# A change to a kernel

A Trainium2 kernel in raw Bass. Each change is traced through the code before it is run; then its result is given, and at the end why.

## The inputs

From the reference program:

~~~python
kernel_name = 'mk_gnn_preln_d4_gnn_r16_1c521f'
~~~

The reference program's inputs, by name, type and shape:

~~~text
x: float32 [3125, 256]
src: int32 [103125]
dst: int32 [103125]
edge_attr_18: float32 [103125, 18]
edge_attr_64: float32 [103125, 64]
edge_type_8: int32 [103125]
edge_weight: float32 [103125]
L0_gnn_Wqkv: float32 [256, 512]
L0_gnn_bqkv: float32 [512]
L0_gnn_Wk_rpe: float32 [18, 128]
L0_gnn_bk_rpe: float32 [128]
L0_gnn_Wq_rpe: float32 [18, 128]
L0_gnn_bq_rpe: float32 [128]
L1_gnn_Wq: float32 [256, 256]
L1_gnn_bq: float32 [256]
L1_gnn_Wk: float32 [256, 256]
L1_gnn_bk: float32 [256]
L1_gnn_Wv: float32 [256, 256]
L1_gnn_bv: float32 [256]
L1_gnn_We: float32 [64, 32]
L1_gnn_be: float32 [32]
L1_gnn_Wo: float32 [256, 256]
L1_gnn_bo: float32 [256]
L1_gnn_ln1_g: float32 [256]
L1_gnn_ln1_b: float32 [256]
L1_gnn_ln2_g: float32 [256]
L1_gnn_ln2_b: float32 [256]
L1_gnn_W1: float32 [256, 1024]
L1_gnn_b1: float32 [1024]
L1_gnn_W2: float32 [1024, 256]
L1_gnn_b2: float32 [256]
L1_gnn_alpha: float32 [1]
L1_gnn_beta: float32 [1]
L2_gnn_weight: float32 [8, 256, 256]
L2_gnn_gamma: float32 [256]
L2_gnn_beta: float32 [256]
L3_gnn_W: float32 [256, 256]
L3_gnn_attn_l: float32 [4, 64]
L3_gnn_attn_r: float32 [4, 64]
L3_gnn_bias: float32 [256]
~~~

## The kernel

This version passes the check below. Parts that the changes do not touch are left out, as marked.

~~~python
from contextlib import ExitStack, contextmanager
import concourse.bass as bass
from concourse import mybir
F32 = mybir.dt.float32
BF16 = mybir.dt.bfloat16
I32 = mybir.dt.int32
ALU = mybir.AluOpType
ACT = mybir.ActivationFunctionType
AX_X = mybir.AxisListType.X
P = 128
N, DIM, E = 3125, 256, 103125
BN = P - 2
# ... lines 13 to 15 left out
G = 8
DUOS = G // 2
TI = 808
ISTEPS = TI // G
# ... lines 20 to 55 left out
            def sbuf(name, shape, dt=F32):
                return ctx.enter_context(nc.sbuf_tensor(f"{label}_{name}", shape, dt))
            @staticmethod
            def sem(name):
                s = nc.alloc_semaphore(f"{label}_{name}")
                sems.append(s)
                return s
# ... lines 63 to 70 left out
def repeated(eng, count):
    return range(count)
def build_constants(pool, C, made):
# ... lines 74 to 80 left out
    link(pool.iota(C.iota_i[:], pattern=[[1, P]], base=0, channel_multiplier=0))
    marks["iota"] = link(pool.tensor_copy(C.iota[:], C.iota_i[:]))
# ... lines 83 to 101 left out
    link(pool.tensor_copy(C.iota_b[:], C.iota[:]))
    for odd in range(2):
        link(pool.tensor_copy(C.columns[:, odd, :], C.iota[:]))
    for i in range(2):
        link(pool.memset(C.columns[:, 1, BN + i:BN + i + 1], float(BN + 1 - i)))
    link(pool.iota(C.iota_i[:, 0:1], pattern=[[0, 1]], base=0, channel_multiplier=-1))
# ... lines 108 to 111 left out
def make_digits(eng, K, lo_i, hi_i, done, link):
# ... lines 113 to 115 left out
    eng.tensor_copy(K.hi_b[:], hi_i[:])
    link(eng.tensor_copy(K.lo_b[:], lo_i[:]))
def make_codes(eng, K, lo_i, hi_i, done, link):
    eng.tensor_scalar(K.seg[:], K.key[:], 1.0, None, ALU.add)
    link(eng.scalar_tensor_tensor(out=lo_i[:], in0=hi_i[:], scalar=float(P), in1=lo_i[:], op0=ALU.mult, op1=ALU.add))
    link(eng.tensor_scalar(lo_i[:], lo_i[:], float(127 * P), float(1 << 16), ALU.add, ALU.mult))
    eng.tensor_copy(K.code, lo_i[:].bitcast(F32)).then_inc(done, 1)
def load_heads(sp, O, landed):
    seg_word = O.rec[0:EP].rearrange("(t q) w -> q t w", q=P)[:, :, O.words["seg"]]
    whole = (TB - 1) * P
    sp.dma_start(O.seg_head[:, 0:TB - 1], seg_word[0, 0:whole].rearrange("(k p) -> p k", p=P)).then_inc(landed, 16)
    sp.dma_start(O.seg_head[0:TLAST, TB - 1:TB], seg_word[0, whole:T].rearrange("(t o) -> t o", o=1)).then_inc(landed, 16)
    sp.dma_start(O.seg_prev[1:P, 0:1], seg_word[P - 1, 0:P - 1].rearrange("(t o) -> t o", o=1)).then_inc(landed, 16)
    sp.dma_start(O.seg_prev[:, 1:TB - 1], seg_word[P - 1, P - 1:whole - 1].rearrange("(k p) -> p k", p=P)).then_inc(landed, 16)
    sp.dma_start(O.seg_prev[0:TLAST, TB - 1:TB], seg_word[P - 1, whole - 1:T - 1].rearrange("(t o) -> t o", o=1)).then_inc(landed, 16)
def store_conts(sp, O, stored):
    sp.dma_start(O.conts.rearrange("(k p) -> p k", p=P), O.cont_key[:]).then_inc(stored, 16)
def load_conts(sp, O, landed):
    sp.dma_start(O.cont_all[:], O.conts.rearrange("(o t) -> o t", o=1).to_broadcast([P, TB * P])).then_inc(landed, 16)
def make_conts(dve, O, step):
    dve.tensor_tensor(O.seg_prev[:], O.seg_prev[:], O.seg_head[:], ALU.is_equal).then_inc(step, 1)
    dve.wait_ge(step, 1)
    dve.tensor_tensor(O.cont_key[:], O.seg_prev[:], O.seg_head[:], ALU.mult).then_inc(step, 1)
class EdgeKeys:
    def __init__(self, order, key, other):
        self.order, self.key, self.other = order, key, other
def sort_all(nc, C, A, x, by_src, by_dst, projected, kv0, q0, acc0, w_attr, attr_weights):
    ps = C.psum
    ROUND = 4
    ROUNDS = ISTEPS // ROUND
    LAYOUT, SPARE, TABLE = 7, 1, 6
    FILLS = 22
    PAIRS_OF_ROUNDS = ISTEPS // (2 * ROUND)
    LAST_ROUND = ISTEPS - PAIRS_OF_ROUNDS * 2 * ROUND
    H = projected.shape[1]
    FA = A["edge_attr_64"].shape[1]
    HALF = G // 2
    KV = kv0.shape[1]
    QW = q0.shape[2]
    QSCALE = 8 ** -0.5
    def at(j, b):
        return lambda k, o: j * (ROUND * k) + (b * k + o)
    def turn_of(j, b):
        return j * (ROUND // 2) + b // 2
    def opening(j, b, n):
        return isinstance(j, int) and j * ROUND + b < n
    def steps(eng, body):
        for j in repeated(eng, ROUNDS):
            for b in range(ROUND):
                body(j, b, (j, b + 1) if b + 1 < ROUND else (j + 1, 0), False)
        body(ROUNDS, 0, None, True)
    def fill_blank(eng, order, part, parts):
        each = -(-STEPS // parts)
        first, end = part * each, min(part * each + each, STEPS)
        eng.dma_start(order.rec[0:EP].rearrange("(s p c) w -> p s (c w)", p=P, c=G)[:, first:end],
                      order.blank[:].rearrange("p c w -> p (c w)").unsqueeze(1).to_broadcast([P, end - first, G * order.width])
                      ).then_inc(order.blanked, 16)
    def rows_main(dram):
        return dram[0:MAIN * P, :].rearrange("(p j) a -> p j a", j=MAIN)
    def rows_rest(dram):
        return dram[MAIN * P:MAIN * P + RCOL * P, :].rearrange("(g p) a -> p g a", p=P)
    with phase(nc, "sort") as ph:
        src_i, dst_i, type_i = (ph.sbuf(name, [P, TI], I32) for name in ("src_i", "dst_i", "type_i"))
        weight = ph.sbuf("weight", [P, TI])
        rel_i = ph.sbuf("rel_i", [P, TI], I32)
# ... lines 181 to 186 stand in the diff
            K.code = codes[:, i, :]
            K.hi_b, K.lo_b = ph.sbuf(f"{name}_hi", [P, TI], BF16), ph.sbuf(f"{name}_lo", [P, TI], BF16)
            K.seg = ph.sbuf(f"{name}_seg", [P, TI])
            K.rec = ph.sbuf(f"{name}_rec", [P, ROUND, G, K.order.width])
            K.pos_i = ph.sbuf(f"{name}_pos_i", [P, ROUND, G], I32)
        hot_hi = ph.sbuf("hot_hi", [P, 2, HALF, P, 2], BF16)
        hot_lo = ph.sbuf("hot_lo", [P, 2, HALF, P, 2], BF16)
        hot_hi_t = ph.sbuf("hot_hi_t", [P, 2, G, P])
        hist = ph.sbuf("hist", [NB, P])
        cum = ph.sbuf("cum", [NB, P])
        full_i = ph.sbuf("full_i", [NB, 2], I32)
        room = ph.sbuf("room", [NB, 1])
        before_row = ph.sbuf("before_row", [NB, 1])
        end_row = ph.sbuf("end_row", [NB, 1])
        duo_i = ph.sbuf("duo_i", [NB, T // 2], I32)
        duo_f = ph.sbuf("duo_f", [NB, T // 2])
        behind = ph.sbuf("behind", [NB, T // 2])
        duo_at = ph.sbuf("duo_at", [1, T // 2])
        duo_hi = ph.sbuf("duo_hi", [1, STEPS])
        duo_lo = ph.sbuf("duo_lo", [1, STEPS])
        starts = ph.sbuf("starts", [NB, P])
        table = ph.sbuf("table", [P, 2, P])
        junk = ph.sbuf("junk", [P, G, 3 * P], BF16)
        earlier = ph.sbuf("earlier", [P, 2, P], BF16)
        base = ph.sbuf("base", [P, 2, G])
        rank = ph.sbuf("rank", [P, 2, G])
        key_cur = ph.sbuf("key_cur", [P, 2, G])
        code_cur = ph.sbuf("code_cur", [P, 2, G], BF16)
        next_hi = ph.sbuf("next_hi", [P, 2, HALF, NB, 2], BF16)
        next_lo = ph.sbuf("next_lo", [P, 2, HALF, P, 2], BF16)
        space = acc0[:].rearrange("p b w -> p (b w)").bitcast(BF16)
        of_hi, of_lo = 2 * ROUND * HALF * NB * 2, 2 * ROUND * HALF * P * 2
        round_hi = space[:, 0:of_hi].rearrange("p (r b m n i) -> p r b m n i", r=2, b=ROUND, m=HALF, n=NB)
        round_lo = space[:, of_hi:of_hi + of_lo].rearrange("p (r b m n i) -> p r b m n i", r=2, b=ROUND, m=HALF, n=P)
        iota_twice = ph.sbuf("iota_twice", [P, P, 2], BF16)
        feat = ph.sbuf("feat", [P, ROUND, G, FA])
        feat_t = ph.sbuf("feat_t", [P, 2, HALF, P])
        feat_out = ph.sbuf("feat_out", [P, 2, G, H])
        duo_w = ph.sbuf("duo_w", [P, 2 * H])
        stats = ph.sbuf("stats", [P, 6])
        moments = ph.sbuf("moments", [P, 2])
        root = ph.sbuf("root", [P, 3])
        shift = ph.sbuf("shift", [P, 1])
        cur = ph.sbuf("cur", [P, DIM])
        cur_t = ph.sbuf("cur_t", [P, 2, P])
        qkv_w = ph.sbuf("qkv_w", [P, 2, QW + KV])
        qkv_b = ph.sbuf("qkv_b", [P, QW + KV])
        kv_row = ph.sbuf("kv_row", [P, KV])
        loads = [(src_i, A["src"]), (dst_i, A["dst"]), (type_i, A["edge_type_8"]), (weight, A["edge_weight"])]
        PARTS = 3
        padded = ph.sem("padded")
        made = ph.sem("made")
        duo_made = ph.sem("duo_made")
        duo_cleared = ph.sem("duo_cleared")
        attr_cleared = ph.sem("attr_cleared")
        x_cleared = ph.sem("x_cleared")
        set_up = ph.sem("set_up")
        x_in = ph.sem("x_in")
        duo_in = ph.sem("duo_in")
        attr_in = ph.sem("attr_in")
        loaded = [ph.sem(f"loaded{k}") for k in range(4)]
        weights_in = ph.sem("weights_in")
        dve_step = ph.sem("dve_step")
        pool_step = ph.sem("pool_step")
        coded = [ph.sem(f"coded{k}") for k in range(2)]
        rel_made = ph.sem("rel_made")
        dve_made, pool_made = [0], [0]
        def link(dve, ins):
            dve_made[0] += 1
            ins.then_inc(dve_step, 1)
            dve.wait_ge(dve_step, dve_made[0])
        def pool_link(pool, ins):
            pool_made[0] += 1
            ins.then_inc(pool_step, 1)
# ... lines 261 to 266 stand in the diff
        feat_turned = ph.sem("feat_turned")
        feat_taken = ph.sem("feat_taken")
        feat_made = ph.sem("feat_made")
        feat_staged = ph.sem("feat_staged")
        feat_stored = [ph.sem(f"feat_stored{b}") for b in range(2)]
        feat_dram = A["edge_attr_64"]
# ... lines 273 to 278 stand in the diff
        def lay_out(dve, counts, done):
            dve.wait_ge(sums, 4 * done + 1)
            link(dve, dve.tensor_copy(hist[:], counts))
            link(dve, dve.tensor_tensor_scan(cum[:], C.ones[0:NB, :], hist[:], 0.0, ALU.mult, ALU.add))
            link(dve, dve.tensor_scalar(full_i[:, 0:1], cum[:, P - 1:P], float(DUO - 1), None, ALU.add))
            link(dve, dve.tensor_scalar(full_i[:, 1:2], full_i[:, 0:1], 8, None, ALU.arith_shift_right))
            dve.tensor_scalar(room[:], full_i[:, 1:2], float(DUO), None, ALU.mult).then_inc(starts_ready, 1)
            dve.wait_ge(starts_ready, 3 * done + 1)
            dve.wait_ge(sums, 4 * done + 2)
            link(dve, dve.tensor_copy(before_row[:], ps[0:NB, LAYOUT, 500:501]))
            dve.scalar_tensor_tensor(out=starts[:], in0=cum[:], scalar=before_row[:], in1=hist[:],
                                     op0=ALU.add, op1=ALU.subtract).then_inc(starts_ready, 1)
            link(dve, dve.tensor_tensor(end_row[:], before_row[:], room[:], ALU.add))
            dve.tensor_scalar(behind[:], duo_f[:], end_row[:], None, ALU.is_ge).then_inc(starts_ready, 1)
        def lay_out_blocks(dve, O, done):
            dve.wait_ge(sums, 4 * done + 4)
            dve.tensor_scalar(O.has_edges[:], ps[:, LAYOUT, 440:440 + NB], 0.0, None, ALU.is_gt)
            link(dve, dve.tensor_scalar(duo_at[:], ps[0:1, LAYOUT, 0:T // 2], float(NB - 1), None, ALU.min))
            duo = duo_at[:].rearrange("o (s m) -> o m s", m=PAIRS)
            link(dve, dve.scalar_tensor_tensor(out=duo_hi[:], in0=duo[:, 3], scalar=32.0, in1=duo[:, 2], op0=ALU.mult, op1=ALU.add))
            link(dve, dve.scalar_tensor_tensor(out=duo_lo[:], in0=duo[:, 1], scalar=32.0, in1=duo[:, 0], op0=ALU.mult, op1=ALU.add))
            dve.scalar_tensor_tensor(out=O.duo_block[:], in0=duo_hi[:], scalar=1024.0, in1=duo_lo[:], op0=ALU.mult, op1=ALU.add)
        def rows_before(pe, done):
            pe.wait_ge(starts_ready, 3 * done + 1)
            pe.matmul(ps[0:NB, LAYOUT, 500:501], C.upper[0:NB, 0:NB], room[:], start=True, stop=True).then_inc(sums, 1)
        def block_sums(pe, done):
            pe.wait_ge(starts_ready, 3 * done + 3)
            pe.transpose(ps[:, LAYOUT, 440:440 + NB], hist[:], C.ident[0:NB, 0:NB]).then_inc(sums, 1)
            pe.matmul(ps[0:1, LAYOUT, 0:T // 2], C.ones[0:NB, 0:1], behind[:], start=True, stop=True).then_inc(sums, 1)
        marks = {}
        class Opening:
            @staticmethod
            def gpsimd(pool):
                for (tile, _), pad in zip(loads, (N, N, 0, 0.0)):
                    pool.memset(tile[:, MAIN + RCOL:TI], pad).then_inc(padded, 1)
                marks.update(build_constants(pool, C, made))
                pool.iota(duo_i[:], pattern=[[DUO, T // 2]], base=0, channel_multiplier=0).then_inc(duo_made, 1)
                pool.memset(duo_w[:], 0.0).then_inc(duo_cleared, 1)
                pool.memset(w_attr[:], 0.0).then_inc(attr_cleared, 1)
                pool.wait_ge(attr_cleared, 1)
                pool.memset(x[96:P], 0.0).then_inc(x_cleared, 1)
                pool.wait_ge(x_cleared, 1)
                pool.memset(x[:, NB - 1, :], 0.0).then_inc(x_cleared, 1)
                pool.memset(hot_hi_t[:], 0.0)
                pool.memset(hot_hi[:], 0.0)
                pool.memset(table[:], 0.0)
                for K in keys_of:
                    pool.memset(K.rec[:], 0.0)
                    pool.memset(K.order.seg_prev[:], 0.0)
                    pool.memset(K.order.seg_head[:], 0.0)
                pool.memset(junk[:, 0, 0:1], 0.0).then_inc(set_up, 1)
            @staticmethod
            def scalar(act):
                act.wait_ge(made, marks["by_src"])
# ... lines 333 to 338 stand in the diff
                    sp.wait_ge(padded, k + 1)
                    sp.dma_start(tile[:, 0:MAIN], dram[0:MAIN * P].rearrange("(p j) -> p j", j=MAIN)).then_inc(loaded[k], 16)
                    with nc.allow_non_contiguous_dma(reason="the last columns hold neighbouring edges in neighbouring partitions"):
                        sp.dma_start(tile[:, MAIN:MAIN + RCOL], dram[MAIN * P:MAIN * P + RCOL * P].rearrange("(g p) -> p g", p=P)
                                     ).then_inc(loaded[k], 16)
                    sp.dma_start(tile[0:RLAST, MAIN + RCOL:MAIN + RCOL + 1],
                                 dram[E - RLAST:E].rearrange("(p o) -> p o", o=1)).then_inc(loaded[k], 16)
                sp.wait_ge(duo_cleared, 1)
                for c in range(2):
                    sp.dma_start(duo_w[c * FA:c * FA + FA, c * H:c * H + H], A["L1_gnn_We"]).then_inc(duo_in, 16)
                sp.wait_ge(attr_cleared, 1)
                for c in range(G // 2):
                    for i, (w, bias) in enumerate(attr_weights):
                        r0 = c * by_src.width
                        cols = slice(i * QW, i * QW + QW)
                        sp.dma_start(w_attr[r0:r0 + by_src.attrs, c % 2, cols], w).then_inc(attr_in, 16)
                        r0 += by_src.words["one"]
                        sp.dma_start(w_attr[r0:r0 + 1, c % 2, cols], bias.rearrange("(o n) -> o n", o=1)).then_inc(attr_in, 16)
                full = (NB - 1) * BN
                sp.wait_ge(x_cleared, 2)
                sp.dma_start(x[0:BN, 0:NB - 1, :], A["x"][0:full].rearrange("(b p) w -> p b w", p=BN)).then_inc(x_in, 16)
                sp.dma_start(x[0:LAST, NB - 1, :], A["x"][full:N]).then_inc(x_in, 16)
                sp.dma_start(qkv_w[:], A["L0_gnn_Wqkv"].rearrange("(k p) n -> p k n", p=P)).then_inc(weights_in, 16)
                sp.dma_start(qkv_b[:], A["L0_gnn_bqkv"].rearrange("(o n) -> o n", o=1).to_broadcast([P, QW + KV])).then_inc(weights_in, 16)
                sp.wait_ge(set_up, 1)
            @staticmethod
            def vector(dve):
                dve.wait_ge(made, marks["iota"])
                dve.tensor_copy(iota_twice[:], bc(C.iota[:], 2))
                dve.memset(earlier[:, 0, :], 1.0)
                dve.wait_ge(made, marks["ones"])
# ... lines 370 to 378 stand in the diff
                            dve.wait_ge(hist_used, j * 2 + r - 1)
                        for b in range(ROUND):
                            ones(j, r, b)
                dve.wait_ge(hist_used, 2 * PAIRS_OF_ROUNDS - 1)
                for b in range(ROUND):
                    ones(PAIRS_OF_ROUNDS, 0, b)
                dve.wait_ge(hist_used, 2 * PAIRS_OF_ROUNDS)
                for b in range(LAST_ROUND - ROUND):
                    ones(PAIRS_OF_ROUNDS, 1, b)
                make_codes(dve, keys_of[0], lo_i, hi_i, coded[0], lambda ins: link(dve, ins))
                dve.wait_ge(duo_made, 1)
                dve.tensor_copy(duo_f[:], duo_i[:])
                dve.wait_ge(set_up, 1)
                one = by_src.words["one"]
                dve.memset(keys_of[0].rec[:, :, :, one:one + 1], 1.0).then_inc(rel_made, 1)
            @staticmethod
            def other_keys(dve):
                dve.wait_ge(loaded[1], 16 * PARTS)
                make_digits(dve, keys_of[1], lo_i, hi_i, coded[1], lambda ins: link(dve, ins))
                make_codes(dve, keys_of[1], lo_i, hi_i, coded[1], lambda ins: link(dve, ins))
                dve.wait_ge(loaded[2], 16 * PARTS)
                dve.scalar_tensor_tensor(out=rel_i[:], in0=src_i[:], scalar=8.0, in1=type_i[:], op0=ALU.mult, op1=ALU.add
                                         ).then_inc(rel_made, 1)
            @staticmethod
            def tensor(pe):
# ... lines 404 to 411 stand in the diff
                                             start=False, stop=False, skip_group_check=True)
# ... lines 413 to 421 stand in the diff
            O, A_, rec = K.order, K.order.attrs, K.rec
            reci = rec[:].bitcast(I32)
            name = O.label
            pos_i = K.pos_i
            hot_ready = ph.sem(f"{name}_hot_ready")
            seg_ready = ph.sem(f"{name}_seg_ready")
            words_ready = ph.sem(f"{name}_words_ready")
            attrs_in = [ph.sem(f"{name}_attrs_in{u}") for u in range(ROUND // 2)]
            turned = ph.sem(f"{name}_turned")
            turned_copied = ph.sem(f"{name}_turned_copied")
            keys_ready = ph.sem(f"{name}_keys_ready")
            ranked = ph.sem(f"{name}_ranked")
            table_ready = ph.sem(f"{name}_table_ready")
            looked_up = ph.sem(f"{name}_looked_up")
            row_used = [ph.sem(f"{name}_row_used{b}") for b in range(2)]
            table_moved = ph.sem(f"{name}_table_moved")
            pos_ready = ph.sem(f"{name}_pos_ready")
            scattered = [ph.sem(f"{name}_scattered{b}") for b in range(ROUND)]
            scatters_begun = ph.sem(f"{name}_scatters_begun")
            words_begun = ph.sem(f"{name}_words_begun")
            loads_begun = ph.sem(f"{name}_loads_begun")
            def sync(sp):
                beside.sync_start(sp)
                def body(j, b, ahead, tail):
                    if tail:
                        sp.wait_ge(scattered[b], j * P)
                        sp.dma_start(rec[:, b, 0:RCOL, 0:A_], rows_rest(attr_dram)).then_inc(attrs_in[0], 16)
                        sp.dma_start(rec[0:RLAST, b, RCOL, 0:A_], attr_dram[E - RLAST:E, :]).then_inc(attrs_in[0], 16)
                    elif b % 2 == 0:
                        sp.wait_ge(scattered[b], j * P)
                        sp.sem_inc(loads_begun, 1)
                        sp.wait_ge(scattered[b + 1], j * P)
                        sp.dma_start(rec[:, b:b + 2, :, 0:A_],
                                     rows_main(attr_dram)[:, bass.ds(at(j, b)(G, 0), 2 * G), :].rearrange("p (s c) a -> p s c a", s=2)
                                     ).then_inc(attrs_in[b // 2], 16)
                    beside.sync(sp, j, b, tail)
                steps(sp, body)
                beside.sync_end(sp)
            def gpsimd(pool):
                pool.wait_ge(O.blanked, 16 * beside.fills)
                def body(j, b, ahead, tail):
                    pool.wait_ge(words_ready, at(j, b)(1, 1))
                    pool.wait_ge(attrs_in[b // 2], j * 16 + (32 if tail else 16))
                    for d in range(PAIRS):
                        pool.wait_ge(pos_ready, at(j, b)(PAIRS, d + 1))
                        pool.sem_inc(scatters_begun, 1)
                        for c in (2 * d, 2 * d + 1):
                            pool.indirect_dma_start(O.rec, bass.IndirectOffsetOnAxis(ap=pos_i[:, b, c:c + 1], axis=0),
                                                    rec[:, b, c, :], None).then_inc(scattered[b], 16)
                steps(pool, body)
            def scalar(act):
                beside.scalar_start(act)
                if prior:
                    act.wait_ge(prior.ranked, 2 * ISTEPS)
                    act.wait_ge(prior.looked_up, G * ISTEPS)
                act.wait_ge(coded[done], 1)
                act.wait_ge(rel_made, done + 1)
                def keys(j, b):
                    u, cols = b % 2, bass.ds(at(j, b)(G, 0), G)
                    act.copy(key_cur[:, u, :], K.code[:, cols])
                    act.copy(code_cur[:, u, :], K.code[:, cols]).then_inc(seg_ready, 1)
                def turn(j, b, h):
                    act.wait_ge(turned, at(j, b)(2, h + 1))
                    act.copy(hot_hi_t[0:NB, b % 2, 4 * h:4 * h + 4, :], ps[0:NB, 0, :].rearrange("k (c e) -> k c e", c=4)
                             ).then_inc(turned_copied, 1)
                def record_words(j, b):
                    cols = bass.ds(at(j, b)(G, 0), G)
                    act.wait_ge(scattered[b], j * P)
                    act.sem_inc(words_begun, 1)
                    for w, src, whole in words:
                        last = act.copy((reci if whole else rec)[:, b, :, O.words[w]], src[:, cols])
# ... lines 493 to 497 left out
                act.copy(table[0:NB, 0, :], starts[:]).then_inc(table_ready, 1)
                record_words(0, 0)
                def body(j, b, ahead, tail):
                    n = at(j, b)
                    for d in range(PAIRS):
                        act.wait_ge(table_moved, n(PAIRS, d + 1))
                        act.wait_ge(looked_up, n(G, 2 * d))
                        act.copy(table[0:NB, (d + 1) % 2, :], ps[0:NB, TABLE, 0:P]).then_inc(table_ready, 1)
# ... lines 506 to 516 left out
            def vector(dve):
                def one_hots(j, b):
                    position_ones(dve, K, hot_hi[:, b % 2, :, 0:NB, :], hot_lo[:, b % 2], bass.ds(at(j, b)(G, 0), G), hot_ready)
# ... lines 520 to 529 left out
                def body(j, b, ahead, tail):
                    n, u = at(j, b), b % 2
                    for h in range(2):
                        dve.wait_ge(keys_ready, n(2, h + 1))
                        for c in range(4 * h, 4 * h + 4):
                            first, mates = (0, P) if c % 2 else (1, 0)
                            end = P * (c % 4) + P
                            last = dve.scalar_tensor_tensor(out=junk[:, c, 0:P + mates].rearrange("p (t e) -> p t e", e=P),
# ... lines 538 to 541 left out
                        for c in range(4 * h, 4 * h + 4):
                            dve.wait_ge(looked_up, n(G, c + 1))
                            dve.scalar_tensor_tensor(out=junk[:, c, 2 * P:3 * P], in0=ps[:, 2 + c % 2, 0:P], scalar=1.0,
# ... lines 545 to 556 left out
            def tensor(pe):
# ... lines 558 to 577 left out
                if prior:
                    pe.wait_ge(prior.ranked, 2 * ISTEPS)
# ... lines 580 to 608 left out
                pe.wait_ge(table_ready, PAIRS * ISTEPS + 1)
# ... lines 610 to 615 left out
        def all_scattered(eng, done_pass):
            for b in range(ROUND):
# ... lines 618 to 620 left out
        class FirstPass:
# ... lines 622 to 629 left out
            def sync(sp, j, b, tail):
                if not opening(j, b, ROUND):
                    sp.wait_ge(feat_turned, at(j, b)(1, 1) - ROUND)
# ... lines 633 to 641 left out
            def vector(dve, j, b, tail):
# ... lines 643 to 645 left out
                position_ones(dve, keys_of[1], next_hi[:, u], next_lo[:, u], bass.ds(at(j, b)(G, 0), G), next_ready)
# ... lines 647 to 653 left out
            def count(pe, u, tiles):
                for c in tiles:
                    last = pe.matmul(ps[0:NB, TABLE, P:2 * P], next_hi[:, u, c // 2, :, c % 2], next_lo[:, u, c // 2, :, c % 2],
                                     start=False, stop=False, skip_group_check=True)
                return last
            @classmethod
            def tensor_count(cls, pe, j, b):
# ... lines 661 to 663 left out
                cls.count(pe, (b + 1) % 2, range(G)).then_inc(next_used, 1)
            @staticmethod
            def multiply(pe, j, b):
                pe.wait_ge(feat_taken, at(j, b)(1, 1))
                for i in range(HALF):
# ... lines 669 to 671 left out
            def tensor(cls, pe, j, b, d, tail):
                if d == 0 and not opening(j, b, 1):
                    cls.multiply(pe, *((j, b - 1) if b else (j - 1, ROUND - 1)))
                if d == 2:
# ... lines 676 to 680 left out
                    for i in range(HALF):
# ... lines 682 to 685 left out
            def tensor_end(cls, pe):
                cls.multiply(pe, ROUNDS, 0)
                pe.wait_ge(next_ready, 2 * ISTEPS)
                cls.count(pe, (ISTEPS + 1) % 2, range(G))
# ... lines 690 to 692 left out
            def scalar_start(act):
                act.wait_ge(set_up, 1)
# ... lines 695 to 697 left out
            def stage(act, j, b):
                act.wait_ge(feat_made, at(j, b)(1, 1))
                act.wait_ge(feat_stored[b % 2], turn_of(j, b) * 16)
                act.copy(feat_out[:, b % 2], ps[:, SPARE, 0:HALF * 2 * H].rearrange("p (c w) -> p c w", c=G)).then_inc(feat_staged, 1)
            @classmethod
            def scalar(cls, act, j, b, d, tail):
                last = None if opening(j, b, 1) else ((j, b - 1) if b else (j - 1, ROUND - 1))
# ... lines 705 to 719 left out
                if d == 3:
                    act.wait_ge(feat_turned, at(j, b)(1, 1))
                    act.copy(feat_t[:, b % 2], ps[:, SPARE, :].rearrange("p (i e) -> p i e", i=HALF)).then_inc(feat_taken, 1)
            @classmethod
            def scalar_end(cls, act):
                cls.stage(act, ROUNDS, 0)
                act.wait_ge(feat_staged, ISTEPS)
# ... lines 727 to 743 left out
        class SecondPass:
            fills = FILLS
            @staticmethod
            def sync_start(sp):
                sp.wait_ge(feat_stored[0], (ISTEPS // 2 + 2) * 16)
                sp.wait_ge(feat_stored[1], ISTEPS // 2 * 16)
# ... lines 750 to 757 left out
            def store(sp, j):
                sp.wait_ge(qkv_staged, j * 2 + 2)
                sp.sem_inc(stores_begun, 1)
                sp.dma_start(kv0[bass.ds(j * BN, BN), :], kv_row[0:BN, :]).then_inc(kv_stored, 16)
            @classmethod
            def sync(cls, sp, j, b, tail):
                if b == 1 and not opening(j, b, ROUND):
# ... lines 765 to 783 left out
            def vector(dve, j, b, tail):
# ... lines 785 to 791 left out
                if b == 0:
# ... lines 793 to 795 left out
                    dve.sem_inc(moments_begun, 1)
# ... lines 797 to 815 left out
            def tensor_start(pe):
                pe.wait_ge(feat_staged, ISTEPS)
# ... lines 818 to 842 left out
            def scalar(act, j, b, d, tail):
# ... lines 844 to 848 left out
                if b == 1 and d == 3:
                    act.wait_ge(shift_ready, j * 2 + 2)
                    act.activation(cur[:], x[:, bass.ds(j, 1), :].rearrange("p o w -> p (o w)"), ACT.Relu,
                                   bias=shift[:], scale=root[:, 2:3]).then_inc(cur_ready, 1)
                if b == 2 and d == 1:
                    act.wait_ge(cur_turned, j + 1)
                    act.copy(cur_t[:], ps[:, SPARE, 0:2 * P].rearrange("p (k e) -> p k e", k=2)).then_inc(cur_copied, 1)
# ... lines 856 to 858 left out
        first = scatter(keys_of[0], A["edge_attr_18"], [("seg", keys_of[0].seg, False), ("lo", keys_of[0].lo_b, False), ("idx", dst_i, True)],
                        FirstPass, ps[0:NB, LAYOUT, 0:P], 0, None)
        second = scatter(keys_of[1], projected, [("seg", keys_of[1].seg, False), ("lo", keys_of[1].lo_b, False), ("idx", src_i, True),
# ... lines 862 to 892 left out
def make_constants(nc, ctx):
    def sb(name, shape, dt=F32):
        return ctx.enter_context(nc.sbuf_tensor(name, shape, dt))
    C = Consts()
    C.psum = ctx.enter_context(nc.psum_tensor("banks", [P, 8, 512], F32))
    C.ident, C.ident_b = sb("ident", [P, P]), sb("ident_b", [P, P], BF16)
    C.lower, C.upper = sb("lower", [P, P]), sb("upper", [P, P])
    C.ones, C.to_next = sb("ones", [P, P]), sb("to_next", [P, P])
    C.zeros_b = sb("zeros_b", [P, P], BF16)
    C.iota, C.iota_i, C.iota_b = sb("iota", [P, P]), sb("iota_i", [P, P], I32), sb("iota_b", [P, P], BF16)
    C.columns, C.minus_p = sb("columns", [P, 2, P]), sb("minus_p", [P, 1])
    C.far_blank = sb("far_blank", [P, DIM + 2 * MOST_HEADS])
    C.far_blanked = nc.alloc_semaphore("far_blanked")
# ... lines 906 to 922 left out
def edge_layer(nc, C, L, label, tab, q, acc, w_attr=None, beside=None):
# ... lines 924 to 930 left out
    QW = L.q_width
# ... lines 932 to 974 left out
    with phase(nc, label) as ph:
# ... lines 976 to 980 left out
        apart = ph.sbuf("apart", [P, G, P], BF16)
        off = ph.sbuf("off", [P, G, P], BF16)
        lo_b = ph.sbuf("lo_b", [P, G], BF16)
# ... lines 984 to 1041 left out
        with ph.block() as block:
# ... lines 1043 to 1067 left out
            def _(pool):
                def body(j, b):
                    r = b % BUFS
                    pool.wait_ge(rec_in[b // LOAD], j * 16 + 16)
                    for c in range(G):
                        if c % 4 == 0:
                            if not first_steps(j, b, BUFS):
                                pool.wait_ge(summed, at(j, b)(PAIRS, c // 2 + 2) - BUFS * PAIRS)
                            pool.sem_inc(gathers_begun, 1)
# ... lines 1077 to 1081 left out
            def _(pe):
                if kind == 3:
                    pe.wait_ge(parts_ready, 5)
                def spread_lo(j, b, h):
# ... lines 1086 to 1092 left out
                    for c in range(4):
                        last = pe.matmul(ps[:, LO_BANKS[h], P * c:P * c + P], lo_b[:, 4 * h + c:4 * h + c + 1].to_broadcast([P, P]),
# ... lines 1095 to 1163 left out
                def turn_scores(j, b):
# ... lines 1165 to 1173 left out
                    pe.sem_inc(turns_begun, 1)
                    bank, c0 = SCORE_AT
                    pe.transpose(ps[0:HG, bank, c0:c0 + P], score[:].rearrange("p g h -> p (g h)"), C.ident[:]).then_inc(score_turned, 1)
                def turn_back(j, b):
# ... lines 1178 to 1187 left out
                    pe.sem_inc(turns_begun, 1)
# ... lines 1189 to 1304 left out
            def _(act):
                ends_rows = C.ends[0:T, 0:OW].rearrange("(i q) w -> q i w", q=2)
                def columns(j, b):
                    act.wait_ge(rec_in[b // LOAD], j * 16 + 16)
                    act.copy(lo_b[:], rec[:, b, :, lo])
                    act.copy(seg_wide[:], rec[:, b, :, seg:seg + 1].to_broadcast([P, G, H])).then_inc(cols_ready, 1)
                def part(j, b, h):
                    act.wait_ge(lo_rows, at(j, b)(2, h + 1))
                    act.activation(apart[:, 4 * h:4 * h + 4, :], ps[:, LO_BANKS[h], :].rearrange("p (c e) -> p c e", c=4), ACT.Abs,
                                   bias=C.minus_p[:]).then_inc(lo_apart, 1)
                def hot_rows(j, b, h):
# ... lines 1316 to 1319 left out
                    act.activation(hot_t[:, b % 2, 4 * h:4 * h + 4, :], apart[:, 4 * h:4 * h + 4, :], ACT.Relu, bias=1.0, scale=-1.0
                                   ).then_inc(hot_t_ready, 1)
                def front(j, b):
                    n = at(j, b)
                    act.wait_ge(front_turned, n(1, 1))
                    if kind == 0:
                        if not first_steps(j, b, 2):
                            act.wait_ge(at_edges, n(DU, 0) - DU)
                        act.copy(attr_t[:, b % 2], ps[0:K, 0, 0:2 * P].rearrange("k (h e) -> k h e", h=2)).then_inc(attrs_copied, 1)
# ... lines 1329 to 1338 left out
                def one_hot(j, b, between=None):
                    n = at(j, b)
                    act.wait_ge(placed, n(2, 2))
                    for c in range(G):
                        last = act.activation(off[:, c, :], C.columns[:, c % 2, :], ACT.Abs, bias=column[:, b % 2, c:c + 1], scale=-1.0)
# ... lines 1344 to 1349 left out
                    act.activation(hot[:, b % 2], off[:], ACT.Relu, bias=1.0, scale=-1.0).then_inc(hot_ready, 1)
# ... lines 1351 to 1353 left out
                def tails(j, b):
                    act.wait_ge(exp_turned, at(j, b)(1, 1))
                    if kind == 0:
                        r = b % BUFS
                        act.copy(kv[:, r, :, koff + DIM:koff + MW], ps[:, 0, EXP_AT:EXP_AT + HG].rearrange("p (c h) -> p c h", c=G))
                        act.copy(kv[:, r, :, koff + MW:koff + OW], ps[:, 7, OW:OW + HG].rearrange("p (c h) -> p c h", c=G)
                                 ).then_inc(tail_copied, 1)
                        return
                    act.copy(kv[:, b % BUFS, :, koff + DIM:koff + OW].rearrange("p c (i h) -> p i c h", i=2),
                             ps[:, 0, 2 * P:2 * P + 2 * HG].rearrange("p (i c h) -> p i c h", i=2, c=G)).then_inc(tail_copied, 1)
                def move_sums(j, b, pairs):
# ... lines 1365 to 1368 left out
                    for m in pairs:
                        act.wait_ge(summed, n(PAIRS, m + 1))
                        if kind == 1:
                            act.copy(acc[:, bass.ds(blocks[m], 1), :].rearrange("p o w -> p (o w)"), ps[:, 6 + m % 2, 0:OW]
                                     ).then_inc(acc_kept, 1)
                            act.copy(pair_sums[ENDS:P, b % HELD, m, :], ps[ENDS:P, 6 + m % 2, 0:OW]).then_inc(sums_copied, 1)
                            continue
                        if not first_steps(j, b, 1):
                            act.wait_ge(added, n(PAIRS, m) - (PAIRS - 1))
                        act.copy(pair_sums[:, b % HELD, m, :], ps[:, 6 + m % 2, 0:OW]).then_inc(sums_copied, 1)
# ... lines 1379 to 1595 left out
def relation_sums(nc, C, O, label, tab, acc):
# ... lines 1597 to 1621 left out
    with phase(nc, label) as ph:
# ... lines 1623 to 1633 left out
        with ph.block() as block:
# ... lines 1635 to 1647 left out
            def _(pool):
                def body(j, b, ahead):
# ... lines 1650 to 1653 left out
                    pool.sem_inc(gathers_begun, 1)
# ... lines 1655 to 1675 left out
            def _(dve):
                dve.tensor_copy(ps[:, IOTA, 0:P], C.iota[:]).then_inc(cleared, 1)
# ... lines 1678 to 1709 left out
    first, end = PARTS[part]
# ... lines 1711 to 1767 left out
def move_parts(act, C, L, S):
    for k in range(TB):
        act.wait_ge(S.conts_summed, k + 1)
        act.copy(S.sums[:, k, 0:L.msg_width], C.psum[:, FAR_BANKS[k % len(FAR_BANKS)], 0:L.msg_width]).then_inc(S.sums_ready, 1)
# ... lines 1772 to 1776 left out
        pool.indirect_dma_start(S.far_dram, bass.IndirectOffsetOnAxis(ap=S.row_i[:, k:k + 1], axis=0), S.sums[:, k, :], None
                                ).then_inc(S.far_out, 16)
# ... lines 1779 to 1798 left out
def exponentials(act, S, part):
    scale = S.shift[:, :, blocks_in(part), :]
    act.wait_ge(S.shift_ready, 2 * part + 2)
    act.activation(scale, scale, ACT.Exp).then_inc(S.scale_ready, 1)
# ... lines 1803 to 1834 left out
def group_join(dve, L, S, home, g, done, extra=0):
# ... lines 1836 to 1858 left out
def split_parts(nc, C, L, ph, S, beside=Alone):
    H, O, MW, OW, ps = L.heads, L.order, L.msg_width, L.out_width, C.psum
    dh = DIM // H
    with ph.block() as block:
        @block.gpsimd
        def _(pool):
            pool.memset(S.conts[:, TB - 1, :], 0.0).then_inc(S.cleared, 1)
            pool.iota(S.dump_i[:], pattern=[[P, TB]], base=FAR_ROWS + 1, channel_multiplier=1).then_inc(S.dump_ready, 1)
# ... lines 1867 to 1891 left out
        def _(act):
            act.copy(S.far[96:P].rearrange("p b w -> p (b w)"), C.far_blank[96:P, 0:1].to_broadcast([P - 96, NB * OW])
# ... lines 1894 to 1951 left out
        last = dve.bn_aggr(out=M.moments[:, b, :], in_=M.stats[:, b, :])
# ... lines 1953 to 1964 left out
def join_and_project(nc, C, L, label, far_dram, home, x, tables, x_kept, h_kept, ln, weights, key_bias, q_scale, heads):
    ps, O = C.psum, L.order
    KV = 2 * DIM
    TURNED = 2
    KV_BANK, Q_BANK = (4, 6), (5, 7)
    with phase(nc, label) as ph:
        S = Parts(ph, L, far_dram)
# ... lines 1972 to 1976 left out
        bias = ph.sbuf("bias", [P, KV + DIM])
# ... lines 1978 to 1999 left out
        class Weights:
            @staticmethod
            def sync(sp):
# ... lines 2003 to 2005 left out
                for cols, (w, vec) in zip(columns, weights):
                    sp.dma_start(weight[:, :, cols], w.rearrange("(k p) n -> p k n", p=P)).then_inc(weights_in, 16)
                    sp.dma_start(bias[:, cols], vec.rearrange("(o n) -> o n", o=1).to_broadcast([P, DIM])).then_inc(weights_in, 16)
                sp.dma_start(key_more[:], key_bias.rearrange("(o n) -> o n", o=1).to_broadcast([P, DIM // heads])).then_inc(weights_in, 16)
            @staticmethod
            def tensor(pe):
                pe.wait_ge(vectors_in, 32)
                pe.wait_ge(weights_in, 112)
                for bank, cols in ((KV_BANK[0], slice(0, KV)), (Q_BANK[0], slice(KV, KV + DIM))):
                    for k in range(2):
                        last = pe.matmul(ps[:, bank, 0:cols.stop - cols.start], offset[:, k:k + 1].to_broadcast([P, P]), weight[:, k, cols],
# ... lines 2017 to 2022 left out
            def scalar(act):
                act.wait_ge(offset_done, 1)
                act.wait_ge(gain_ready, 1)
                for k in range(2):
                    for cols, factor in ((slice(0, KV), gain), (slice(KV, KV + DIM), gain_q)):
                        act.activation(weight[:, k, cols], weight[:, k, cols], ACT.Identity, bias=C.far_blank[:, 0:1], scale=factor[:, k:k + 1]
                                       ).then_inc(weights_scaled, 1)
            @staticmethod
            def vector(dve):
# ... lines 2032 to 2035 left out
                dve.tensor_tensor(bias[:, 0:KV], ps[:, KV_BANK[0], :], bias[:, 0:KV], ALU.add).then_inc(bias_step, 1)
                dve.tensor_tensor(bias[:, KV:KV + DIM], ps[:, Q_BANK[0], 0:DIM], bias[:, KV:KV + DIM], ALU.add).then_inc(bias_step, 1)
                dve.wait_ge(bias_step, 2)
                keys = bias[:, 0:DIM].rearrange("p (h d) -> p h d", h=heads)
                dve.tensor_tensor(keys, keys, key_more[:].unsqueeze(1).to_broadcast([P, heads, DIM // heads]), ALU.add).then_inc(bias_step, 1)
                dve.tensor_scalar(bias[:, KV:KV + DIM], bias[:, KV:KV + DIM], q_scale, None, ALU.mult).then_inc(bias_step, 1)
        S.split_tiles(L, ph.sbuf)
        split_parts(nc, C, L, ph, S, Weights)
        with ph.block() as block:
# ... lines 2045 to 2091 left out
            def _(act):
                def copy_turned(t, i):
# ... lines 2094 to 2099 left out
                    act.copy(hn_t[:, b % 2], ps[:, TURNED + b % 2, 0:2 * P].rearrange("p (k e) -> p k e", k=2)).then_inc(turned_copied, 1)
                exponentials(act, S, 0)
                exponentials(act, S, 1)
                for t in range(GROUPS + 1):
# ... lines 2104 to 2113 left out
                    if inside:
# ... lines 2115 to 2117 left out
                        for i, b in enumerate(members(g)):
                            act.activation(h[:, g % 2, i, :], x[:, b, :], ACT.Relu, bias=M1.shift[:, b:b + 1], scale=M1.root[:, 2, b:b + 1]
                                           ).then_inc(h_ready, 1)
                    copy_turned(t, 4)
                    if inside:
# ... lines 2123 to 2126 left out
                        for i, b in enumerate(members(g)):
                            act.activation(hn[:, g % 2, i, :], h[:, g % 2, i, :], ACT.Identity, bias=M2.shift[:, b:b + 1],
                                           scale=M2.root[:, 2, b:b + 1]).then_inc(hn_ready, 1)
            @block.vector
            def _(dve):
# ... lines 2132 to 2134 left out
                def evacuate(t, i):
# ... lines 2136 to 2141 left out
                    dve.tensor_tensor(stage[:, b % 3, :], ps[:, KV_BANK[b % 2], :], bias[:, 0:KV], ALU.add).then_inc(staged, 1)
                    dve.wait_ge(x_stored[b // GROUP % 2], 16 * (b // GROUP // 2) + 16)
                    dve.tensor_tensor(x[:, b, :], ps[:, Q_BANK[b % 2], 0:DIM], bias[:, KV:KV + DIM], ALU.add).then_inc(q_kept, 1)
# ... lines 2145 to 2180 left out
def join_and_forward(nc, C, L, label, far_dram, home, x, rel, x_kept, h_kept, out_w, out_b, alpha_dram, ln, w1, b1, w2, b2, beta_dram, rel_w):
# ... lines 2182 to 2191 left out
    with phase(nc, label) as ph:
        S = Parts(ph, L, far_dram)
# ... lines 2194 to 2271 left out
        with ph.block() as block:
# ... lines 2273 to 2312 left out
            def _(pe):
                count = {"turn": 0, "out": 0, "forward": 0, "tables": 0}
                def turn(rows):
                    t = count["turn"]
# ... lines 2317 to 2321 left out
                    count["turn"] += 1
                    return t
                def banks_free():
                    pe.wait_ge(y_ready, count["out"])
                    pe.wait_ge(x_ready, count["forward"])
                    pe.wait_ge(staged, CHUNKS * count["tables"])
# ... lines 2328 to 2330 left out
                def multiply_out(b, t):
# ... lines 2332 to 2337 left out
                    count["out"] += 1
# ... lines 2339 to 2351 left out
                def second(b):
# ... lines 2353 to 2358 left out
                    count["forward"] += 1
# ... lines 2360 to 2362 left out
                def chunks(b, t):
                    pe.wait_ge(turned_copied, t + 1)
                    for c in range(CHUNKS):
                        if count["tables"]:
# ... lines 2367 to 2371 left out
                    count["tables"] += 1
# ... lines 2373 to 2408 left out
            def _(act):
                readers = []
                def copy_turned(multiplied, value):
# ... lines 2412 to 2415 left out
                    act.copy(turned_t[:, t % 3], ps[:, TURNED + t % 2, 0:2 * P].rearrange("p (k e) -> p k e", k=2)).then_inc(turned_copied, 1)
                    readers.append((multiplied, value))
                def norm_y(b):
                    act.wait_ge(M1.shift_ready, 2 * (b // GROUP) + 2)
                    act.activation(yn[:, b % 3, :], y[:, b // GROUP % 2, b % GROUP, :], ACT.Identity, bias=M1.shift[:, b:b + 1],
                                   scale=M1.root[:, 2, b:b + 1]).then_inc(yn_ready, 1)
                def gelus(b):
                    if b >= 2:
                        act.wait_ge(forward_done, b - 1)
                    for f in range(FB):
                        if f % FH == 0:
                            act.wait_ge(hidden_mult, 2 * b + f // FH + 1)
                        act.activation(hidden[:, b % 2, f, :], ps[:, HIDDEN + f // FH, P * (f % FH):P * (f % FH) + P], ACT.Gelu,
                                       bias=bias1[:, f:f + 1]).then_inc(hidden_ready, 1)
                def norm_x(b):
                    act.wait_ge(M2.shift_ready, 2 * (b // GROUP) + 2)
                    act.activation(h2[:, b % 3, :], x[:, b, :], ACT.Relu, bias=M2.shift[:, b:b + 1], scale=M2.root[:, 2, b:b + 1]
                                   ).then_inc(h2_ready, 1)
                def evacuate(b):
                    for c in range(CHUNKS):
# ... lines 2436 to 2439 left out
                        act.copy(stage[:, n % SLOTS, :], ps[:, CHUNK_BANK[c], :]).then_inc(staged, 1)
# ... lines 2441 to 2515 left out
def batch_norm_and_tables(nc, C, label, agg, x, right, feat, gamma_dram, beta_dram, w_dram, att_l_dram, att_r_dram):
# ... lines 2517 to 2521 left out
    with phase(nc, label) as ph:
# ... lines 2523 to 2566 left out
        with ph.block() as block:
# ... lines 2568 to 2619 left out
            def _(act):
# ... lines 2621 to 2630 left out
                def norm(b):
# ... lines 2632 to 2634 left out
                    act.activation(h[:, b % 3, :], x[:, b, :], ACT.Relu, bias=shift[:, b:b + 1], scale=root[:, 2, b:b + 1]
                                   ).then_inc(h_ready, 1)
                def copy_turned(b):
# ... lines 2638 to 2640 left out
                    act.copy(h_t[:, b % 2], ps[:, TURNED + b % 2, 0:2 * P].rearrange("p (k e) -> p k e", k=2)).then_inc(turned_copied, 1)
                def evacuate(b):
# ... lines 2643 to 2646 left out
                    act.copy(stage[:, b % 3, :], ps[:, PRODUCT + b % 4, 0:WIDE]).then_inc(staged, 1)
# ... lines 2648 to 2722 left out
def combine(nc, C, L, label, far_dram, home, target, bias_dram, out):
    O = L.order
    with phase(nc, label) as ph:
        S = Parts(ph, L, far_dram)
        bias = ph.sbuf("bias", [P, DIM])
# ... lines 2728 to 2731 left out
        class Bias(Alone):
            @staticmethod
            def sync(sp):
                sp.dma_start(bias[:], bias_dram.rearrange("(o n) -> o n", o=1).to_broadcast([P, DIM])).then_inc(bias_in, 16)
            @staticmethod
            def vector(dve):
                dve.wait_ge(bias_in, 16)
                for g in range(GROUPS):
                    group = target[:, group_of(g), :]
                    dve.tensor_tensor(group, group, bias[:].unsqueeze(1).to_broadcast([P, GROUP, DIM]), ALU.add).then_inc(bias_added, 1)
# ... lines 2742 to 2769 left out
def build(nc, A, out):
    with ExitStack() as ctx:
        C = make_constants(nc, ctx)
        by_src = make_order(nc, ctx, "by_src", 18, 32, one=18, seg=19, lo=20, idx=21)
        by_dst = make_order(nc, ctx, "by_dst", 32, 40, seg=32, lo=33, idx=34, rel=35, weight=36)
        C.orders = (by_src, by_dst)
        x = ctx.enter_context(nc.sbuf_tensor("x", [P, NB, DIM], F32))
        def table(name, rows, cols):
            return nc.dram_tensor(name, (rows, cols), F32, kind="Internal").ap()
        C.ends = table("ends", TB * P, DIM + 2 * MOST_HEADS)
        C.far_tables = [(heads, table(f"far{i}", FAR_ROWS + TB * P, DIM + 2 * heads))
                        for i, heads in enumerate((16, 8, A["L3_gnn_attn_l"].shape[0]))]
# ... lines 2782 to 2835 left out
~~~

## The check

Each version is built for the chip and then run in the instruction-level simulator with its race detector on. The run must end, and the outputs must be finite and agree with the reference within bounds. A version can fail by a data race, a semaphore race, a deadlock, NaN or inf, wrong values, a read of memory that it has not written, or a refusal by the build. The simulator fills memory that was never written with NaN and refuses most reads of bytes that still belong to an earlier tile. The race detector takes semaphore waits and drains, with what follows from them, as order. Queue order serves between TensorE's matmuls and transposes, except in the row-tile case below; on another engine it does not order a compute instruction's write after an earlier compute instruction's read, whatever the distance. It also counts as data races, when nothing orders them, two engines on one PSUM bank and 32-partition quadrant, reads included; two matmuls from different row tiles of one tiling mode into one bank and quadrant; and two Pool instructions in which different Q7 cores both read or both write the same 16 partitions, the cores being counted from each operand's start partition. A wait on an engine's compute instruction covers its earlier compute instructions. Most reads of SBUF or PSUM bytes last written under another tensor's name are refused, padding included.

## Change 1, to the kernel above

~~~diff
--- before.py
+++ after.py
@@ -181,6 +181,7 @@
         hi_i = rel_i
         lo_i = ph.sbuf("lo_i", [P, TI], I32)
         codes = ph.sbuf("codes", [P, 2, TI], BF16)
+        lo_f = ph.sbuf("lo_f", [P, TI])
         keys_of = (EdgeKeys(by_src, src_i, dst_i), EdgeKeys(by_dst, dst_i, src_i))
         for i, K in enumerate(keys_of):
             name = K.order.label
@@ -261,6 +262,9 @@
             pool.wait_ge(pool_step, pool_made[0])
         hist_ready = ph.sem("hist_ready")
         hist_used = ph.sem("hist_used")
+        digits_ready = ph.sem("digits_ready")
+        lo_spread = ph.sem("lo_spread")
+        hist_lo_ready = ph.sem("hist_lo_ready")
         sums = ph.sem("sums")
         feat_in = [ph.sem(f"feat_in{b}") for b in range(ROUND)]
         feat_last = ph.sem("feat_last")
@@ -273,6 +277,8 @@
         starts_ready = ph.sem("starts_ready")
         def position_ones(dve, K, hi_out, lo_out, cols, ready):
             for out, digit, size in ((hi_out, K.hi_b, NB), (lo_out, K.lo_b, P)):
+                if out is None:
+                    continue
                 dve.tensor_tensor(out, iota_twice[:, 0:size, :].unsqueeze(1).to_broadcast([P, HALF, size, 2]),
                                   digit[:, cols].rearrange("p (m i) -> p m i", i=2).unsqueeze(2).to_broadcast([P, HALF, size, 2]),
                                   ALU.is_equal).then_inc(ready, 1)
@@ -333,6 +339,24 @@
                 for k in range(2):
                     act.wait_ge(loaded[k], 16 * PARTS)
                 fill_blank(act, by_src, 0, 1)
+                act.wait_ge(digits_ready, 1)
+                act.copy(lo_f[:], keys_of[0].lo_b[:]).then_inc(lo_spread, 1)
+                def low_ones(t, r):
+                    first = t * (ROUND * G) + (ROUND - 1) * G
+                    apart = junk[:, HALF * r:HALF * r + HALF, 0:2 * P].rearrange("p m (n i) -> p m n i", i=2)
+                    if t >= 2:
+                        act.wait_ge(hist_lo_ready, t - 1)
+                    for c in range(G):
+                        if (t, c) == (0, 0):
+                            act.wait_ge(lo_spread, 1)
+                        last = act.activation(apart[:, c // 2, :, c % 2], C.iota[:], ACT.Abs, bias=lo_f[:, first + c:first + c + 1], scale=-1.0)
+                    last.then_inc(lo_spread, 1)
+                    if t >= 2:
+                        act.wait_ge(hist_used, t - 1)
+                    act.wait_ge(lo_spread, t + 2)
+                    act.activation(round_lo[:, r, ROUND - 1], apart, ACT.Relu, bias=1.0, scale=-1.0).then_inc(hist_lo_ready, 1)
+                for t in range(2 * PAIRS_OF_ROUNDS + 1):
+                    low_ones(t, t % 2)
             @staticmethod
             def sync(sp):
                 for k, (tile, dram) in enumerate(loads):
@@ -370,9 +394,10 @@
                 dve.tensor_copy(earlier[:, 1, :], C.lower[:])
                 dve.wait_ge(loaded[0], 16 * PARTS)
                 make_digits(dve, keys_of[0], lo_i, hi_i, coded[0], lambda ins: link(dve, ins))
+                dve.sem_inc(digits_ready, 1)
                 def ones(j, r, b):
                     cols = bass.ds(j * (2 * ROUND * G) + (r * ROUND + b) * G, G)
-                    position_ones(dve, keys_of[0], round_hi[:, r, b], round_lo[:, r, b], cols, hist_ready)
+                    position_ones(dve, keys_of[0], round_hi[:, r, b], None if b == ROUND - 1 else round_lo[:, r, b], cols, hist_ready)
                 for j in repeated(dve, PAIRS_OF_ROUNDS):
                     for r in range(2):
                         if not (isinstance(j, int) and j == 0):
@@ -404,8 +429,9 @@
                 counts = ps[0:NB, LAYOUT, 0:P]
                 pe.wait_ge(made, marks["zeros"])
                 pe.matmul(counts, C.zeros_b[:, 0:NB], C.zeros_b[:], start=True, stop=False, skip_group_check=True)
-                def count(ready, r, steps_in):
+                def count(ready, low_ready, r, steps_in):
                     pe.wait_ge(hist_ready, ready)
+                    pe.wait_ge(hist_lo_ready, low_ready)
                     for b in range(steps_in):
                         for c in range(G):
                             last = pe.matmul(counts, round_hi[:, r, b, c // 2, :, c % 2], round_lo[:, r, b, c // 2, :, c % 2],
@@ -413,9 +439,11 @@
                     last.then_inc(hist_used, 1)
                 for j in repeated(pe, PAIRS_OF_ROUNDS):
                     for r in range(2):
-                        count(j * (4 * ROUND) + (r + 1) * (2 * ROUND), r, ROUND)
-                count(PAIRS_OF_ROUNDS * (4 * ROUND) + 2 * ROUND, 0, ROUND)
-                count(2 * ISTEPS, 1, LAST_ROUND - ROUND)
+                        t = 2 * j + r
+                        count((t + 1) * (2 * ROUND - 1), t + 1, r, ROUND)
+                rounds = 2 * PAIRS_OF_ROUNDS + 1
+                count(rounds * (2 * ROUND - 1), rounds, 0, ROUND)
+                count(2 * ISTEPS - rounds, rounds, 1, LAST_ROUND - ROUND)
                 pe.matmul(counts, C.zeros_b[:, 0:NB], C.zeros_b[:], start=False, stop=True, skip_group_check=True).then_inc(sums, 1)
                 pe.wait_ge(set_up, 1)
         def scatter(K, attr_dram, words, beside, counts, done, prior):
~~~

### Trace

1. Hunks, in order.
- Hunk 1 adds `lo_f`, [P, 808] fp32, 3232 bytes per partition.
- Hunk 2 adds the semaphores `digits_ready`, `lo_spread` and `hist_lo_ready`.
- Hunk 3 lets `position_ones` skip an output that is None.
- Hunk 4 gives ScalarE, in `Opening.scalar`, a wait on `digits_ready`, a copy into `lo_f`, and `low_ones`. That uses `junk[:, 4r:4r+4, 0:256]` as scratch and writes `round_lo[:, r, 3]`.
- Hunk 5 makes VectorE increment `digits_ready` and skip the low half at b = 3.
- Hunks 6 and 7 make TensorE wait on `hist_lo_ready` as well, with new `hist_ready` thresholds.

2. Counts on `hist_ready`. ISTEPS = 808/8 = 101, PAIRS_OF_ROUNDS = 101 // 8 = 12, LAST_ROUND = 101 - 96 = 5. A full round now gives 2+2+2+1 = 7 increments. `count((t + 1) * (2 * ROUND - 1), ...)` asks 7 at t = 0, 91 at t = 12 and 168 at t = 23. The 25th round asks 175. The final partial round has one step, b = 0, with both halves: 175 + 2 = 177, and `2 * ISTEPS - rounds` = 202 - 25 = 177. The numbers agree.

3. Counts on `hist_lo_ready`. ScalarE runs t = 0..24, one increment each, so it ends at 25. TensorE asks t + 1 for t = 0..23, then 25 and 25. The last partial round has only b = 0, whose low half VectorE writes, so 25 is enough. All increments come from ScalarE Relu instructions in order.

4. Columns. `first = t * 32 + 24`. At t = 0 this is 24..31, at t = 12 it is 408..415, at t = 24 it is 792..799. VectorE's step (j, r, 3) covers `j*64 + r*32 + 24`, which is the same range. 799 is below 808.

5. Reuse of `round_lo[:, r, 3]`. At t = 2 ScalarE waits `hist_used` >= 1, so round 0 is fully counted before slot r = 0 is overwritten. At t = 24 it waits 23, which is round 22 with r = 0. Correct. VectorE writes only b = 0..2 of `round_lo`, so the two engines' bytes stay apart.

6. Order inside ScalarE. The copy to `lo_f` takes `lo_spread` to 1, and the first Abs waits for that. Each round's eighth Abs adds one, and the Relu waits t + 2: at t = 0 it waits 2, and at t = 24 it waits 26, the total. Scratch slot r is rewritten at t only after `hist_lo_ready` >= t - 1, which means Relu t - 2 is complete. At t = 2 the wait is 1. This closes both the read-after-write and the write-after-read on ScalarE.

7. Is `lo_b` ready? `link(eng.tensor_copy(K.lo_b[:], lo_i[:]))` makes VectorE wait for its completion before `dve.sem_inc(digits_ready, 1)`. The later VectorE work of this block writes `lo_i`, `codes` and `seg`, and not `keys_of[0].lo_b`. No deadlock appears either: VectorE gets there on `loaded[0]`, which ScalarE has no part in.

8. Values and shapes. Abs(lo - n) is an integer of at most 127, exact in bf16, and Relu(1 - that) is 1 or 0. `apart[:, c // 2, :, c % 2]` is [P, 128] with step 2 within 256 of the 384 columns, matching `C.iota` [P, 128]. The Relu's operands are both [P, 4, 128, 2]. The bias `lo_f[:, k:k+1]` is an SBUF [P, 1] operand in fp32. `C.iota` has its mark before `by_src` as far as the printed lines show; the numbering of the marks is left out.

9. Space. Growth is 3232 bytes. The printed tiles of this phase come to roughly 110 KB, but the widths of `acc0`, `q0` and the order tiles are in left-out lines, so no total can be formed. A refusal cannot be shown or excluded.

10. Who else touches `junk` while `Opening` runs? The Pool stream ends with `pool.memset(junk[:, 0, 0:1], 0.0).then_inc(set_up, 1)`. That writes row 0, column 0 on all partitions. ScalarE at t = 0, c = 0 writes `apart[:, 0, :, 0]`, that is `junk[:, 0, 0:256:2]`, which includes column 0. The same bytes are written again at t = 2, 4, ..., 24 and read by each even Relu. Both engines therefore write the same two bytes.

11. Is there an order between them? The waits ahead of ScalarE's first Abs are:
- `made` >= `marks["by_src"]`, a mark from `build_constants`, issued on Pool before `duo_i`, the clears and the `junk` memset.
- `loaded[0]` and `loaded[1]`, which depend through SyncE on `padded` only, the Pool's first memsets.
- `digits_ready`, which comes from VectorE after `marks["iota"]`, `marks["ones"]` and `loaded[0]`; left-out marks can come only from `build_constants`.
- `lo_spread`, its own.

None reaches `set_up`. The later waits `hist_lo_ready` and `hist_used` do not either: TensorE's `pe.wait_ge(set_up, 1)` follows all the counting, and VectorE's stands after `make_codes`.

12. Is there an order the other way, with Pool behind ScalarE? After `build_constants` Pool waits only on `attr_cleared` and `x_cleared`, both its own. So the memset is unordered with the Abs writes and with the Relu reads. Before the change `junk` was first used by VectorE in `scatter`, behind `dve.wait_ge(set_up, 1)`, and that made the marker memset harmless.

13. Later users of `junk`. VectorE writes it in the scatter body after `lay_out` waited on `sums`, which TensorE raises after `hist_lo_ready` >= 25. That direction is ordered.

14. Weighing. Counts, columns, precision and ring reuse hold. The overlap on `junk[:, 0, 0:1]` between Pool's `set_up` memset and ScalarE's scratch is open on every schedule, since no wait chain joins them, and a race detector working from semaphore order should report it. Were it to land badly, one count for digit 0 would be off, but the race would be met first. The space growth remains a smaller risk. The forecast is a data race in SBUF.

Verdict before the run: it fails with a data race (chance of passing: 4 in 100).

### Result

The version failed with a data race.

~~~text
RaceCondition: Single-core race (core 0)
WRITE(sort_junk) without proper synchronization with prior op READ(sort_junk) which is Activation instruction #11, but this WRITE is only synchronized with Activation instructions through #0.
Prior Instruction I-7775 : ACT Activation wait:S[sort_lo_spread]>=2 out=[dt.bfloat16@acc0_set+4672:[[14400, 128], [1, 1024]]] in=[dt.bfloat16@sort_junk_set:[[3072, 128], [384, 4], [1, 256]], 1, -1, 0] func=ActivationFunctionType.Relu  update:S[sort_hist_lo_ready]++1
Current Instruction I-140 :  PL Memset out=[dt.bfloat16@sort_junk_set:[[3072, 128], [1, 1]]] mode=Const constant=0  update:S[sort_set_up]++1
~~~

## Trying a fix

Steps 10 to 12 found it: the current write I-140 is Pool's `set_up` memset, and the prior read I-7775 is Activation #11, the t = 0 Relu waiting `lo_spread` >= 2. The marker needs bytes outside ScalarE's scratch; moving it avoids an added wait.

~~~diff
--- before.py
+++ after.py
@@ -333,5 +333,5 @@
                     pool.memset(K.order.seg_prev[:], 0.0)
                     pool.memset(K.order.seg_head[:], 0.0)
-                pool.memset(junk[:, 0, 0:1], 0.0).then_inc(set_up, 1)
+                pool.memset(junk[:, G - 1, 2 * P:2 * P + 1], 0.0).then_inc(set_up, 1)
             @staticmethod
             def scalar(act):
~~~

The marker now writes row 7, column 256, while `apart` ends at column 255 of row 7, so even the span of the scratch excludes it. Later VectorE use of `junk` in the scatter stays behind `set_up`. No count, wait or space total changes. The threshold sums agree; the remaining risks are a later race that this one hid and code in left-out lines. Chance of passing: 86 in 100.

The patched version passed the check.

The pass confirms that the race is gone and that no further fault was hidden behind it in the simulator; the patched version was not run on a chip. It cures the fault, since the two engines no longer share bytes. No wait was added, so ScalarE's work may still overlap Pool's clears, and the whole change is kept. The printed lines show no second place to mend.

## Why change 1 failed

The rule that decides is the check's: order comes from semaphore waits and drains. The Trainium skill's overview calls unsynchronised concurrent access to the same memory a real hazard.

In the passing kernel the printed uses of `junk` by another engine are VectorE's in `scatter`, which `dve.wait_ge(set_up, 1)` in `Opening.vector` puts behind the marker. ScalarE's new use came before any such wait.

On a chip (not run), a zero landing between Abs and Relu becomes a 1, so false counts enter the histogram that sets record positions.

The trace in hindsight. The forecast before the first run was right, by the real cause. Steps 10 to 12 decided it.

Step 14 is false in "one count for digit 0 would be off": the memset covers 128 partitions, so up to 128 false ones can enter column 0 of `counts`, spread over up to 25 rows.

The other numbers recount correctly: 7 per round, 175 and 177, 25, columns 792..799, `lo_spread` 26.

Step 9's space doubt is settled, since both the failing and the patched version built. Step 8's mark order and step 13's place of `lay_out` rested on left-out lines; the pass of the patched version supports both for the checker.

To carry over. When a change lends an existing tile as scratch to another engine in an earlier stage, list every other read and write of that tile that may still be open then, marker memsets that only carry an increment included, and find the wait or drain that orders each against the new use, or, between two compute engines on an SBUF tile, keep their bytes apart.
